# A change to a kernel

A Trainium2 kernel in raw Bass. Each change is traced through the code before it is run; then its result is given, and at the end why.

## The inputs

The reference program's inputs, by name, type and shape:

~~~text
x: float32 [16, 256, 256]
ctx_1024: float32 [16, 77, 256]
g_xattn: float32 [1]
g_ffn: float32 [1]
L0_xattn_ln1_g: float32 [256]
L0_xattn_ln1_b: float32 [256]
L0_xattn_ln2_g: float32 [256]
L0_xattn_ln2_b: float32 [256]
L0_xattn_Wq: float32 [256, 1024]
L0_xattn_Wkv: float32 [256, 2048]
L0_xattn_Wo: float32 [1024, 256]
L0_ffn_router_w: float32 [256, 16]
L0_ffn_router_bias: float32 [16]
L0_ffn_expert_gate_w: float32 [15, 256, 128]
L0_ffn_expert_up_w: float32 [15, 256, 128]
L0_ffn_expert_down_w: float32 [15, 128, 256]
L0_ffn_conv_w: float32 [128, 256, 3]
L0_ffn_shared_up_w: float32 [256, 128]
L0_ffn_shared_down_w: float32 [128, 256]
~~~

## The kernel

This version passes the check below. Parts that the changes do not touch are left out, as marked.

~~~python
from contextlib import ExitStack
from collections import namedtuple
import concourse.bass as bass
from concourse import mybir
F32 = mybir.dt.float32
F32R = mybir.dt.float32r
ACT = mybir.ActivationFunctionType
ALU = mybir.AluOpType
AX = mybir.AxisListType
P = 128
HALF = P // 2
NOWHERE = 1e9
def group(**parts):
    return namedtuple("Group", list(parts))(**parts)
def build(nc, x, ctx_in, g_xattn, g_ffn, ln1_g, ln1_b, ln2_g, ln2_b, Wq, Wkv, Wo,
          router_w, router_bias, gate_w, up_w, down_w, conv_w, sh_up, sh_down, out):
    B, SQ, D = x.shape
    SC = ctx_in.shape[1]
    INNER = Wq.shape[1]
    DH = HALF
    H = INNER // DH
    PAIRS = H // 2
    KD = D // P
    QT = SQ // P
    NT = B * QT
    SKV = SQ + SC
    SKVE = SKV + SKV % 2
    KT = [(i * P, min(P, SKV - i * P)) for i in range((SKV + P - 1) // P)]
    NKT = len(KT)
    EPS = 1e-5
    SCALE = 1.0 / float(DH) ** 0.5
    assert NKT == 3 and KD == 2 and QT == 2
    with ExitStack() as keep:
        X = keep.enter_context(nc.sbuf_tensor("X", [P, NT, D], F32))
        ident = keep.enter_context(nc.sbuf_tensor("ident", [P, P], F32))
        tanh_g = keep.enter_context(nc.sbuf_tensor("tanh_g", [P, 2], F32))
        E = router_w.shape[1]
        TILES = (2 * B * SQ + E * (P - 1)) // P
# ... lines 39 to 42 left out
        kept = routing_state(nc, keep, own)
        att = attention(nc, keep, X, ident, tanh_g, kept, x, ctx_in, g_xattn, g_ffn, ln1_g, ln1_b, ln2_g, ln2_b,
                        Wq, Wkv, Wo, router_w, router_bias, conv_w, sh_up, sh_down, slots_x, own)
        exp = experts(nc, keep, X, ident, tanh_g, kept, att, gate_w, up_w, down_w,
                      slots_x, routed_y, out, own)
# ... lines 48 to 71 stand in the diff
    def sb(name, shape, dt=F32):
        return keep.enter_context(nc.sbuf_tensor(name, shape, dt))
    def sem(name):
        return keep.enter_context(nc.semaphore(name))
    I, KS_ = s["sh_up"].shape[1], s["conv_w"].shape[2]
    assert I == P and NT * E == 512
    return group(
        I=I, KS_=KS_,
        w_cv=sb("w_cv", [P, KS_, KD, I]), w_su=sb("w_su", [P, KD, I]), w_sd=sb("w_sd", [P, D]),
# ... lines 81 to 91 left out
        conv_in=sem("conv_in"), misc_in=sem("misc_in"), route_consts=sem("route_consts"), cv_ready=sem("cv_ready"),
        scattered=[sem("scattered_first"), sem("scattered_second")])
def experts(nc, c, X, ident, tanh_g, kept, att, gate_w, up_w, down_w, slots_x, routed_y, out, s):
    B, SQ, D, KD, QT, NT, EPS, E, TILES = (
        s[n] for n in "B SQ D KD QT NT EPS E TILES".split())
    NE = gate_w.shape[0]
    I, KS_ = kept.I, kept.KS_
# ... lines 99 to 101 left out
    def sb(name, shape, dt=F32):
        return c.enter_context(nc.sbuf_tensor(name, shape, dt))
    def sem(name):
        return c.enter_context(nc.semaphore(name))
# ... lines 106 to 126 left out
    pt, ph, py = att.st[0][:, 0, 0:D], att.st[1][:, 1, 0:I], att.ov[:, 0:D]
# ... lines 128 to 141 left out
    scaled = sem("scaled")
# ... lines 143 to 155 left out
    ys_out = [sem(f"ys_out{i}") for i in range(4)]
    yg_in = [sem(f"yg_in{i}") for i in range(4)]
# ... lines 158 to 183 stand in the diff
                while when and when[0][0] <= i:
                    items.append((kind, when.pop(0)[1]))
        assert shared == B + 2
        for kind, when in (("load", loads), ("sum", sums), ("store", stores)):
            while when:
                items.append((kind, when.pop(0)[1]))
        return items
# ... lines 191 to 203 stand in the diff
            sp.dma_start(w_gu[:, :, k, 0, :], gate_w[:, rows, :].rearrange("e p i -> p e i")).then_inc(exp_in, 16)
            sp.dma_start(w_gu[:, :, k, 1, :], up_w[:, rows, :].rearrange("e p i -> p e i")).then_inc(exp_in, 16)
        sp.dma_start(w_dn[:], down_w.rearrange("e i d -> i e d")).then_inc(exp_in, 16)
        def load(i):
            sp.dma_start(xs[:, i % 4], slots_x[i * P:(i + 1) * P, :]).then_inc(xs_in[i % 4], 16)
        def first_tiles(_):
            sp.wait_ge(att.ov_full, att.N)
            sp.wait_ge(att.y_full, att.N)
            sp.wait_ge(route_exp, 4)
            for done in kept.scattered:
                sp.wait_ge(done, 16 * NT)
            for i in range(4):
                load(i)
        def tile(i):
            if i + 4 < TILES:
                sp.wait_ge(xT_full, i + 1)
                sp.wait_ge(goes_ready, i + 1)
                sp.wait_ge(expert_read, i + 1)
                load(i + 4)
        results = routed_y[0:2 * NT * P, :].rearrange("(i t p) d -> p t i d", i=2, p=P)
        rows_out = out.rearrange("b (q p) d -> p (b q) d", p=P)
        def load_results(b):
            for i in range(4):
                sp.wait_ge(ys_out[i], 4 * min(4 * (b + 1) + E, TILES))
            for t in range(QT * b, QT * (b + 1)):
                if t >= 4:
                    sp.wait_ge(final, t - 3)
                sp.dma_start(yg[:, t % 4], results[:, t]).then_inc(yg_in[t % 4], 16)
        def store(b):
# ... lines 233 to 241 stand in the diff
            if not live(i, 4, TILES)[3]:
                return
            m = i - 3
            pool.wait_ge(ey_ready, m + 1)
            pool.wait_ge(goes_ready, m + 1)
            if m:
                pool.wait_ge(carried, m)
            else:
                pool.wait_ge(pads_set, 2)
            pool.tensor_tensor(pool_carrier[:], kept.e_iota[:, 0:1], kept.e_iota[:, 0:1], ALU.add).then_inc(carried, 1)
# ... lines 252 to 259 stand in the diff
            if on[0]:
# ... lines 261 to 265 left out
                nc.scalar.activation(hT[:, i % 2, :, PAD:PAD + SQ],
                                     pts[:].rearrange("p (k t) -> p k t", k=KD), ACT.Copy).then_inc(hT_ready, 1)
# ... lines 268 to 273 left out
        def weights(tiles):
# ... lines 275 to 278 left out
        def tile(i):
            on = live(i, 4, TILES)
# ... lines 281 to 286 left out
            if on[2]:
# ... lines 288 to 291 left out
                nc.scalar.activation(heT[:, m % 2, :], ph, ACT.Copy).then_inc(heT_ready, 1)
            if on[3]:
                m = i - 3
                act.wait_ge(ey_full, m + 1)
# ... lines 296 to 303 stand in the diff
            steps[0] += 1
            ins.then_inc(weigh, 1)
            dve.wait_ge(weigh, steps[0])
# ... lines 307 to 338 stand in the diff
                    n = QT * m + t
                    last = nc.vector.scalar_tensor_tensor(X[:, n, :], pys[:, t * D:(t + 1) * D], tanh_g[:, 1:2],
                                                          X[:, n, :], ALU.mult, ALU.add)
                last.then_inc(shared_added, 1)
        def weights(tl):
            parts[0] += 1
            n = tl.stop - tl.start
            dve.wait_ge(att.h_rows, tl.stop // QT)
# ... lines 347 to 349 left out
            tt(ex[:, tl, :], kept.logits[:, tl, :], over_e(kept.best[:, tl, 0]), ALU.subtract).then_inc(ex_ready, 1)
# ... lines 351 to 365 left out
        def tile(i):
            on = live(i, 4, TILES)
# ... lines 368 to 376 left out
            if on[1]:
# ... lines 378 to 381 left out
                tt(he[:, m % 2, :], pg[m % 2][:, I:2 * I], act_e[:, m % 2, :], ALU.mult).then_inc(he_ready, 1)
        def add(t, i):
            return nc.vector.scalar_tensor_tensor(X[:, t, :], yg[:, t % 4, i, :], w_top[:, t, i:i + 1],
                                                  X[:, t, :], ALU.mult, ALU.add)
        def combine(b):
            dve.wait_ge(shared_added, b + 1)
            for t in range(QT * b, QT * (b + 1)):
                dve.wait_ge(yg_in[t % 4], 16 * (t // 4 + 1))
                add(t, 0).then_inc(first_added, 1)
# ... lines 391 to 398 stand in the diff
        def shared(i):
            on = live(i, 3, B)
            if on[0]:
# ... lines 402 to 437 left out
        def first_tiles(_):
# ... lines 439 to 442 left out
        def tile(i):
            on = live(i, 4, TILES)
# ... lines 445 to 466 left out
            if on[2]:
# ... lines 468 to 471 left out
                nc.tensor.transpose(ph, he[:, m % 2, :], ident[:]).then_inc(heT_full, 1)
            if on[3]:
# ... lines 474 to 477 left out
                    pe.wait_ge(ey_ready, m)
# ... lines 479 to 485 stand in the diff
    B, SQ, D, SC, INNER, DH, H, PAIRS, KD, QT, SKV, SKVE, KT, NKT, EPS, SCALE, NT, E, TILES = (
        s[n] for n in "B SQ D SC INNER DH H PAIRS KD QT SKV SKVE KT NKT EPS SCALE NT E TILES".split())
    N = B * PAIRS
    UNROLL = 2 * PAIRS
    LAG_S, LAG_T, LAG_AV, LAG_Y = 1, 2, 3, 3
    V_STEPS = {0: 0, 1: 1, 2: 2, 4: 3, 5: 4, 6: 5}
    CLEARED = 8
    assert TILES % CLEARED == 0
# ... lines 494 to 500 stand in the diff
        return c.enter_context(nc.semaphore(name))
    def banks(name, n):
        return [c.enter_context(nc.psum_tensor(f"{name}{i}", [P, 512], F32)) for i in range(n)]
# ... lines 504 to 518 left out
    V = sb("V", [P, NKT, INNER])
# ... lines 520 to 525 left out
    conv_raw = stage[:, 0, 0:D * kept.KS_].rearrange("p (d k) -> p d k", k=kept.KS_)
# ... lines 527 to 535 left out
    hot = sb("hot", [P, 2, QT, 2, E])
    picks = sb("picks", [P, 2, QT, E])
    seen = sb("seen", [P, 2, 3, E])
# ... lines 539 to 543 left out
    placed = sb("placed", [P, QT, 2, E])
# ... lines 545 to 551 stand in the diff
        wkv = weights.enter_context(nc.sbuf_tensor("wkv", [P, 2, KD, 2 * INNER], F32R))
        wo = weights.enter_context(nc.sbuf_tensor("wo", [P, 2, PAIRS, D], F32R))
# ... lines 554 to 580 left out
    pj_free = [sem(f"pj_free{i}") for i in range(len(pj))]
# ... lines 582 to 593 left out
    ot_lo = sem("ot_lo")
    y_full = sem("y_full")
    y_read = sem("y_read")
    h_var = sem("h_var")
    h_std = sem("h_std")
    h_rows = sem("h_rows")
# ... lines 600 to 605 left out
    slots_ready = sem("slots_ready")
# ... lines 607 to 614 stand in the diff
        if b < B:
            order += [("Q", n), ("K", n)]
        if p in V_STEPS and b < B:
            order.append(("V", len(V_STEPS) * b + V_STEPS[p]))
        if p in L_STEPS and b + 1 < B:
# ... lines 620 to 625 left out
        for kind, i in fills(n):
# ... lines 627 to 641 left out
    def pipeline(eng, step):
        def written_out(n):
            bb = n // UNROLL * 2
            step(bb, n - PAIRS * bb, lambda lag: 0 <= n - lag < N)
        for n in range(2 * UNROLL):
            written_out(n)
# ... lines 648 to 655 stand in the diff
        return not isinstance(v, int) or v >= 1
    def wo_half(i):
        return slice(i * PAIRS // 2, (i + 1) * PAIRS // 2)
# ... lines 659 to 664 left out
    def phase(bb, u, has, f):
        if (u - f) % PAIRS or not has(f):
            return None
        j = bb + (u - f) // PAIRS
        return j, ((u - f) // PAIRS) % 2
    H_COLS = ov[:, SQ:2 * SQ]
# ... lines 671 to 673 left out
    RANKS, COUNTS = ranks[:, 0:QT, :], ranks[:, QT, :]
# ... lines 675 to 702 stand in the diff
            if known(j - 1):
# ... lines 704 to 707 left out
                   ALU.subtract, ALU.mult)
# ... lines 709 to 756 stand in the diff
            then(stt(grown[:, 1], grown[:, 1], float(P), room[:], ALU.mult, ALU.subtract))
# ... lines 758 to 767 stand in the diff
            then(tt(place[:], place[:], base[:].unsqueeze(1).to_broadcast([P, QT, E]), ALU.add))
            then(tt(placed[:], hot[:, v], place[:].unsqueeze(2).to_broadcast([P, QT, 2, E]), ALU.mult))
            then(nc.vector.tensor_reduce(slot_f[:], placed[:], AX.X, ALU.add))
            nc.vector.tensor_copy(slot_i[:, v], slot_f[:]).then_inc(slots_ready, 1)
# ... lines 772 to 778 stand in the diff
            ts(h_send[:, v, :, D], h_send[:, v, :, D], float(NT * P), None, ALU.add)
# ... lines 780 to 793 stand in the diff
            nc.vector.tensor_copy(ranks[:].rearrange("p a e -> p (a e)"), ov[:, SQ:SQ + (QT + 1) * E]
# ... lines 795 to 813 stand in the diff
            pool.tensor_tensor(h_scale[:], h_now[:, :, 1], h_consts[:, 0], ALU.add
                               ).then_inc(h_std, 1)
# ... lines 816 to 822 stand in the diff
            j, v = at
            pool.wait_ge(slots_ready if i == 0 else second_ready, j + 1)
            pool.wait_ge(pool_steps, 2 * j + i + 1)
            pool.tensor_tensor(pool_route[:], h_consts[:, 0, 0:1], h_consts[:, 0, 0:1], ALU.add).then_inc(pool_steps, 1)
            for t in range(QT):
                pool.indirect_dma_start(
                    out=slots_x, out_offset=bass.IndirectOffsetOnAxis(ap=slot_i[:, v, t, i:i + 1], axis=0),
# ... lines 830 to 843 stand in the diff
                    pe.wait_ge(h_rows, j + 1)
                else:
                    pe.wait_ge(h_read, KD * j + k)
# ... lines 847 to 853 stand in the diff
            for t in range(QT):
                for k in range(KD):
# ... lines 856 to 862 stand in the diff
            nc.tensor.matmul(RANK_COLS, kept.all_ones[:], seen[:, v, 0:2, :].rearrange("p a e -> p (a e)"),
                             start=True, stop=False)
            nc.tensor.matmul(RANK_COLS, kept.tri[:], picks[:, v].rearrange("p t e -> p (t e)"),
                             start=False, stop=True)
            nc.tensor.matmul(COUNT_COLS, kept.all_ones[:], seen[:, v, 2, :], start=True, stop=True
                             ).then_inc(rank_full, 1)
    def sync(sp):
        sp.dma_start(ctx_t[0:SC, :], ctx_in[0]).then_inc(ctx_loaded, 16)
        rows = x.rearrange("b (q p) d -> p (b q) d", p=P)
        first = slice(0, 2 * QT)
        sp.dma_start(X[:, first, :], rows[:, first, :]).then_inc(x_in, 16)
        for i, v in enumerate((ln1_g, ln1_b, ln2_g, ln2_b)):
            sp.dma_start(gb[:, i, :], v.rearrange("(k p) -> p k", p=P),
                         allow_slow_non_contiguous=True).then_inc(ln_in, 16)
        pieces = [(Wq, k, 0) for k in range(KD)] + [(Wkv, k, n) for n in range(2) for k in range(KD)]
        for i, (w, k, n) in enumerate(pieces):
            if i == 2:
                sp.wait_ge(ctx_used, 1)
                sp.dma_start(ctx_t[0:SC, :], ctx_in[1]).then_inc(ctx_loaded, 16)
            if i >= 2:
                sp.wait_ge(w_lo, i - 1)
            sp.dma_start(stage[:, i % 2, :], w[k * P:(k + 1) * P, n * INNER:(n + 1) * INNER]
                         ).then_inc(w_in[i % 2], 16)
        for i in range(2):
            sp.wait_ge(w_lo, len(pieces) - 1 + i)
            sp.dma_start(wo_stage(i), Wo.rearrange("(q p) d -> p q d", p=P)[:, wo_half(i), :]
                         ).then_inc(wo_in[i], 16)
        sp.wait_ge(zeros_set, 3)
        def step(bb, u, has):
            b = bb + u // PAIRS
            if isinstance(bb, int) and bb == 0 and 1 <= u <= 3:
                part = slice(u * B // 4 * QT if u > 1 else 2 * QT, (u + 1) * B // 4 * QT)
                sp.dma_start(X[:, part, :], rows[:, part, :]).then_inc(x_rest, 16)
            if isinstance(bb, int) and bb == 0 and u < TILES // CLEARED:
                sp.dma_start(slots_x[u * CLEARED * P:(u + 1) * CLEARED * P, :].rearrange("(c p) d -> p c d", p=P),
                             zeros[:].unsqueeze(1).to_broadcast([P, CLEARED, D + 2])).then_inc(slots_clear, 16)
            if isinstance(bb, int) and bb == 0 and u == 4:
                sp.wait_ge(wo_split, 2)
                sp.dma_start(conv_raw, conv_w).then_inc(kept.conv_in, 16)
                sp.dma_start(kept.w_su[:], sh_up.rearrange("(k p) i -> p k i", p=P)).then_inc(kept.misc_in, 16)
                sp.dma_start(kept.w_sd[:], sh_down).then_inc(kept.misc_in, 16)
                sp.dma_start(kept.w_rt[:], router_w.rearrange("(k p) e -> p k e", p=P)).then_inc(kept.misc_in, 16)
                sp.dma_start(kept.bias[:], router_bias.partition_broadcast(P)).then_inc(kept.misc_in, 16)
            if u % PAIRS == 6 and exists(b + 2):
# ... lines 907 to 913 stand in the diff
        pool.memset(eps[:], EPS).then_inc(consts, 1)
# ... lines 915 to 917 left out
        pool.affine_select(out=ident[:], in_=ident[:], compare_op=ALU.not_equal, fill=1.0, base=0,
# ... lines 919 to 930 left out
        def step(bb, u, has):
# ... lines 932 to 952 left out
        def route_tables():
            pool.memset(kept.tri[:], 1.0).then_inc(kept.route_consts, 1)
            pool.memset(kept.all_ones[:], 1.0).then_inc(kept.route_consts, 1)
            pool.memset(h_consts[:, 0], EPS).then_inc(kept.route_consts, 1)
            pool.memset(h_consts[:, 1], -0.5).then_inc(kept.route_consts, 1)
            pool.memset(seen[:].rearrange("p a b e -> p (a b e)"), 0.0).then_inc(kept.route_consts, 1)
            pool.memset(pages[:].rearrange("p a e -> p (a e)"), 0.0).then_inc(kept.route_consts, 1)
            pool.memset(room[:], 0.0).then_inc(kept.route_consts, 1)
            pool.memset(base[:], 0.0).then_inc(kept.route_consts, 1)
            pool.memset(pool_route[:], 0.0).then_inc(pool_steps, 1)
            pool.iota(kept.e_iota[:], [[1, E]], base=0, channel_multiplier=0,
                      allow_small_or_imprecise_dtypes=True).then_inc(kept.route_consts, 1)
            pool.iota(kept.row_id[:], [[P, NT]], base=0, channel_multiplier=1,
                      allow_small_or_imprecise_dtypes=True).then_inc(kept.route_consts, 1)
            pool.iota(kept.own_row[:], [[P, TILES]], base=2 * NT * P, channel_multiplier=1,
                      allow_small_or_imprecise_dtypes=True).then_inc(kept.route_consts, 1)
            pool.wait_ge(kept.route_consts, 11)
            pool.affine_select(out=kept.tri[:], in_=kept.tri[:], compare_op=ALU.is_gt, fill=0.0, base=0,
# ... lines 971 to 977 stand in the diff
        hi = [wq[:, 0, k, :] for k in range(KD)] + \
             [wkv[:, 0, k, n * INNER:(n + 1) * INNER] for n in range(2) for k in range(KD)]
        for i, w in enumerate(hi):
            act.wait_ge(w_in[i % 2], 16 * (i // 2 + 1))
            nc.scalar.activation(w, stage[:, i % 2, :], ACT.Copy).then_inc(w_hi, 1)
        act.wait_ge(gate_in, 32)
        nc.scalar.activation(tanh_g[:], tanh_g[:], ACT.Tanh).then_inc(gates, 1)
        def step(bb, u, has):
            p, r = u % PAIRS, u % 2
            copy = nc.scalar.activation
# ... lines 988 to 994 left out
            if has(LAG_AV):
# ... lines 996 to 999 left out
                copy(OT_hl[:, v, 0, :], ov[:, 0:SQ], ACT.Copy).then_inc(ot_hi, 1)
            if has(0):
                n, bank, _, _ = filled("Q", PAIRS, bb, u)
                act.wait_ge(pj_full, n + 1)
                copy(Q_hl[:, r, 0, :], bank[:, 0:SQ], ACT.Copy, scale=SCALE).then_inc(q_hi, 1)
            if isinstance(bb, int) and bb == 0 and u == 2:
                for i in range(2):
                    act.wait_ge(wo_in[i], 16)
                    copy(wo[:, 0, wo_half(i), :], wo_stage(i), ACT.Copy).then_inc(wo_hi, 1)
            if has(0):
# ... lines 1010 to 1020 stand in the diff
                n, bank, free, _ = filled("V", len(V_STEPS), bb, len(V_STEPS) * (u // PAIRS) + V_STEPS[p])
                act.wait_ge(pj_full, n + 1)
                copy(V[0:kn, kt, half * 512:(half + 1) * 512], bank[0:kn, :], ACT.Copy).then_inc(free, 1)
            if has(LAG_T):
                m, v = PAIRS * bb + u - LAG_T, (u - LAG_T) % 2
# ... lines 1026 to 1032 stand in the diff
            dve.sem_inc(bank, 1)
        dve.wait_ge(tables, 1)
# ... lines 1035 to 1071 left out
        def transposed(bb, j_off, k):
            n, bank, free, _ = filled("L", KD, bb, KD * j_off + k)
# ... lines 1074 to 1078 left out
        def split_rows(bb, j_off, k, v):
            _, _, free, value = filled("L", KD, bb, KD * j_off + k)
# ... lines 1081 to 1101 left out
        def step(bb, u, has):
            b, p, r = bb + u // PAIRS, u % PAIRS, u % 2
            done = PAIRS - 1 + LAG_Y
            if (u - done - 1) % PAIRS == 0 and has(LAG_Y + 1):
# ... lines 1106 to 1111 left out
                last.then_inc(y_read, 1)
            if has(LAG_S):
                m, v = PAIRS * bb + u - LAG_S, (u - LAG_S) % 2
                for i in range(2):
                    dve.wait_ge(st_full, 2 * m + i + 1)
                    nc.vector.tensor_reduce(neg_max[:, v, 2 * i:2 * i + 2], st[i][:, :, 0:SKV], AX.X,
# ... lines 1118 to 1123 stand in the diff
                nc.vector.reciprocal(inv_sum[:, v, :], sums[:, v, :]).then_inc(inv_ready, 1)
            if has(LAG_AV):
                m, v = PAIRS * bb + u - LAG_AV, (u - LAG_AV) % 2
                dve.wait_ge(ot_hi, m + 1)
                tt(OT_hl[:, v, 1, :], ov[:, 0:SQ], OT_hl[:, v, 0, :].bitcast(F32), ALU.subtract
                   ).then_inc(ot_lo, 1)
            if has(0):
                _, bank, free, _ = filled("Q", PAIRS, bb, u)
# ... lines 1132 to 1134 left out
                                               ).then_inc(free, 1)
                _, bank, free, _ = filled("K", PAIRS, bb, u)
# ... lines 1137 to 1143 stand in the diff
                for kt in range(2):
                    dve.wait_ge(pt_full, NKT * m + kt + 1)
                    nc.vector.tensor_copy(PT[:, v, kt, :], st_bank(kt)).then_inc(pt_lo, 1)
# ... lines 1147 to 1157 stand in the diff
            for k in range(KD):
                for i, (a, r) in enumerate(((0, 0), (0, 1), (1, 0))):
# ... lines 1160 to 1162 left out
        def transposes(bb, j_off, k):
            pe.wait_ge(rows_ready, bb + j_off + 1)
            _, bank, free, value = filled("L", KD, bb, KD * j_off + k)
# ... lines 1166 to 1168 left out
            nc.tensor.transpose(bank[:, SQ:SKV], z[0:SC, QT, k * P:(k + 1) * P],
                                ident[0:SC, 0:SC]).then_inc(pj_full, 1)
        def step(bb, u, has):
# ... lines 1172 to 1186 left out
            if has(LAG_S):
                m, r = PAIRS * bb + u - LAG_S, (u - LAG_S) % 2
                _, _, kfree, kvalue = filled("K", PAIRS, bb, u - LAG_S)
# ... lines 1190 to 1202 left out
            if has(LAG_AV):
# ... lines 1204 to 1208 left out
                if q % (PAIRS // 2) == 0:
                    last_v = len(V_STEPS) * ((u - LAG_AV) // PAIRS) + NKT * part + NKT - 1
                    _, _, vfree, vvalue = filled("V", len(V_STEPS), bb, last_v)
# ... lines 1212 to 1221 left out
            if has(0):
# ... lines 1223 to 1226 left out
                _, bank, free, value = filled("Q", PAIRS, bb, u)
# ... lines 1228 to 1231 left out
                    pe.wait_ge(w_lo, 2 * KD)
                _, bank, free, value = filled("K", PAIRS, bb, u)
# ... lines 1234 to 1255 stand in the diff
                turned(1)
            if p in V_STEPS and has(0):
# ... lines 1258 to 1261 left out
                _, bank, free, value = filled("V", len(V_STEPS), bb, len(V_STEPS) * (u // PAIRS) + V_STEPS[p])
# ... lines 1263 to 1265 left out
            if has(LAG_T):
# ... lines 1267 to 1277 stand in the diff
                    for i, (a, r_) in enumerate(((0, 0), (0, 1), (1, 0))):
# ... lines 1279 to 1282 left out
        pe.wait_ge(tables, 1)
# ... lines 1284 to 1302 stand in the diff
        "L0_xattn_ln2_b", "L0_xattn_Wq", "L0_xattn_Wkv", "L0_xattn_Wo", "L0_ffn_router_w",
# ... lines 1304 to 1316 left out
~~~

## The check

Each version is built for the chip and then run in the instruction-level simulator with its race detector on. The run must end, and the outputs must be finite and agree with the reference within bounds. A version can fail by a data race, a semaphore race, a deadlock, NaN or inf, wrong values, a read of memory that it has not written, or a refusal by the build. The simulator fills memory that was never written with NaN and refuses most reads of bytes that still belong to an earlier tile.

## Change 1, to the kernel above

~~~diff
--- before.py
+++ after.py
@@ -48,24 +48,19 @@
         block = keep.enter_context(nc.Block())
         @block.sync
         def _(sp):
-            att.sync(sp)
-            exp.sync(sp)
+            exp.sync(sp, att.sync(sp))
         @block.gpsimd
         def _(pool):
-            att.gpsimd(pool)
-            exp.gpsimd(pool)
+            exp.gpsimd(pool, att.gpsimd(pool))
         @block.scalar
         def _(act):
-            att.scalar(act)
-            exp.scalar(act)
+            exp.scalar(act, att.scalar(act))
         @block.vector
         def _(dve):
-            att.vector(dve)
-            exp.vector(dve)
+            exp.vector(dve, att.vector(dve))
         @block.tensor
         def _(pe):
-            att.tensor(pe)
-            exp.tensor(pe)
+            exp.tensor(pe, att.tensor(pe))
 def routing_state(nc, keep, s):
     B, D, SQ, KD, QT, NT, E = (s[n] for n in "B D SQ KD QT NT E".split())
     U32 = mybir.dt.uint32
@@ -158,26 +153,30 @@
     first_added = sem("first_added")
     final = sem("final")
     stored = sem("stored")
-    EARLY = 7
+    EARLY = 9
     LAST = TILES + 3
+    WEIGHED = QT * (B - 2)
     def plan():
-        routes = list(range(att.first_route, att.last_route + 1))
-        after_shared = {0: 2, 1: 2, 2: 3, 3: 2, 4: 2}
+        steps = list(range(att.N, att.last_step + 1))
+        goes_along = (1, 1, 2, 1, 2, 2, 3, 4, 4)
         items = []
         for i in range(EARLY):
-            items.append(("shared", i))
-            for _ in range(after_shared.get(i, 0)):
-                items.append(("route", routes.pop(0)))
-            if i == 0:
-                items.append(("weights", slice(0, NT - QT)))
-        assert not routes
-        items.append(("weights", slice(NT - QT, NT)))
+            for _ in range(goes_along[i]):
+                items.append(("attend", steps.pop(0)))
+            if i == 2:
+                items.append(("weights", slice(0, WEIGHED)))
+            items += [("shared", i), ("gate", i)]
+        assert not steps
+        items.append(("weights", slice(WEIGHED, NT)))
         shared = EARLY
         loads, sums, stores = ([(4 * b + 20 + n, b) for b in range(B)] for n in (6, 9, 11))
         items.append(("first_tiles", 0))
         for i in range(LAST):
             items.append(("tile", i))
-            if i % 7 == 6 and shared < B + 2:
+            if i % 8 == 0 and EARLY + i // 8 == shared:
+                if i:
+                    items.append(("gate", shared - 1))
+            if i % 8 == 7 and shared < B + 2:
                 items.append(("shared", shared))
                 shared += 1
             for kind, when in (("load", loads), ("store", stores), ("sum", sums)):
@@ -191,13 +190,13 @@
     ORDER = plan()
     def live(i, lags, count):
         return [0 <= i - n < count for n in range(lags)]
-    def follow(eng, route, does):
+    def follow(attend, does):
         for kind, i in ORDER:
-            if kind == "route":
-                route(eng, i)
+            if kind == "attend":
+                attend(i)
             elif kind in does:
                 does[kind](i)
-    def sync(sp):
+    def sync(sp, attend):
         sp.wait_ge(att.pj_full, att.fills)
         for k in range(KD):
             rows = slice(k * P, (k + 1) * P)
@@ -233,9 +232,9 @@
             for t in range(QT * b, QT * (b + 1)):
                 sp.wait_ge(final, t + 1)
                 sp.dma_start(rows_out[:, t, :], X[:, t, :]).then_inc(stored, 16)
-        follow(sp, att.route_sync, {"first_tiles": first_tiles, "tile": tile, "load": load_results, "store": store})
+        follow(attend, {"first_tiles": first_tiles, "tile": tile, "load": load_results, "store": store})
         sp.wait_ge(stored, 16 * NT)
-    def gpsimd(pool):
+    def gpsimd(pool, attend):
         pool.memset(hT[:].rearrange("p a k t -> p (a k) t")[:, :, 0:PAD], 0.0).then_inc(pads_set, 1)
         pool.memset(pool_carrier[:], 0.0).then_inc(pads_set, 1)
         def tile(i):
@@ -252,8 +251,8 @@
             pool.indirect_dma_start(
                 out=routed_y, out_offset=bass.IndirectOffsetOnAxis(ap=goes_to[:, m % 8:m % 8 + 1], axis=0),
                 in_=ys[:, m % 4, :], in_offset=None).then_inc(ys_out[m % 4], 16)
-        follow(pool, att.route_gpsimd, {"tile": tile})
-    def scalar(act):
+        follow(attend, {"tile": tile})
+    def scalar(act, attend):
         parts = [0]
         def shared(i):
             on = live(i, 3, B)
@@ -296,8 +295,8 @@
                 if m >= 4:
                     act.wait_ge(ys_out[m % 4], 16 * (m // 4))
                 nc.scalar.activation(ys[:, m % 4, :], py, ACT.Copy).then_inc(ey_ready, 1)
-        follow(act, att.route_scalar, {"shared": shared, "weights": weights, "tile": tile})
-    def vector(dve):
+        follow(attend, {"shared": shared, "weights": weights, "tile": tile})
+    def vector(dve, attend):
         tt, ts = nc.vector.tensor_tensor, nc.vector.tensor_scalar
         steps, parts = [0], [0]
         def then(ins):
@@ -307,32 +306,33 @@
         def rows(b):
             if b >= 2:
                 dve.wait_ge(t_full, b - 1)
+            if b >= B - 2:
+                dve.wait_ge(att.h_rows, b + 1)
             for t in range(QT):
                 n = QT * b + t
                 last = ts(h_row[:, b % 2, t, :], X[:, n, :], kept.h_mv[:, n, 0:1], kept.h_rstd[:, n:n + 1],
                           ALU.subtract, ALU.mult)
             last.then_inc(h_ready, 1)
         def shared(i):
+            if i == 0:
+                dve.wait_ge(att.h_rows, B - 2)
+                rows(0)
+            if i + 1 < B:
+                rows(i + 1)
+        def gate(i):
             on = live(i, 3, B)
-            if i == 0:
-                dve.wait_ge(att.y_read, B)
-                dve.wait_ge(att.h_rows, B - 1)
-                rows(0)
-                rows(1)
             if on[1]:
                 m = i - 1
                 dve.wait_ge(silu_done, m + 1)
                 if m >= 2:
                     dve.wait_ge(down_full, m - 1)
                 tt(gated[:, m % 2, :], pgs[:, SQ:2 * SQ], act_sh[:, m % 2, :], ALU.mult).then_inc(gated_ready, 1)
+            if on[2]:
+                m = i - 2
                 for t in range(QT):
                     n = QT * m + t
                     last = ts(X[:, n, :], X[:, n, :], x_mul[:, n:n + 1], x_add[:, n:n + 1], ALU.mult, ALU.add)
                 last.then_inc(scaled, 1)
-            if 1 <= i and i + 1 < B:
-                rows(i + 1)
-            if on[2]:
-                m = i - 2
                 dve.wait_ge(down_full, m + 1)
                 dve.wait_ge(scaled, m + 1)
                 for t in range(QT):
@@ -391,8 +391,8 @@
             for t in range(QT * b, QT * (b + 1)):
                 dve.wait_ge(first_added, t + 1)
                 add(t, 1).then_inc(final, 1)
-        follow(dve, att.route_vector, {"shared": shared, "weights": weights, "tile": tile, "sum": combine})
-    def tensor(pe):
+        follow(attend, {"shared": shared, "gate": gate, "weights": weights, "tile": tile, "sum": combine})
+    def tensor(pe, attend):
         for i, free in enumerate(att.pj_free):
             last = max(n for n in range(att.fills) if n % len(att.pj) == i)
             pe.wait_ge(free, last // len(att.pj) + 2)
@@ -479,7 +479,7 @@
                 nc.tensor.matmul(py, heT[:, m % 2, :],
                                  w_dn[:, bass.ds(e, 1), :].rearrange("p a d -> p (a d)"),
                                  start=True, stop=True).then_inc(ey_full, 1)
-        follow(pe, att.route_tensor, {"shared": shared, "first_tiles": first_tiles, "tile": tile})
+        follow(attend, {"shared": shared, "first_tiles": first_tiles, "tile": tile})
     return group(sync=sync, gpsimd=gpsimd, scalar=scalar, vector=vector, tensor=tensor)
 def attention(nc, c, X, ident, tanh_g, kept, x, ctx_in, g_xattn, g_ffn, ln1_g, ln1_b, ln2_g, ln2_b,
               Wq, Wkv, Wo, router_w, router_bias, conv_w, sh_up, sh_down, slots_x, s):
@@ -494,7 +494,7 @@
     U32 = mybir.dt.uint32
     I32 = mybir.dt.int32
     NE = E - 1
-    L_STEPS = {3: 0, 4: 1}
+    L_STEPS = {4: 0, 5: 1}
     def sb(name, shape, dt=F32):
         return c.enter_context(nc.sbuf_tensor(name, shape, dt))
     def sem(name):
@@ -545,7 +545,7 @@
     ranks = sb("ranks", [P, 3, E])
     slot_f = sb("slot_f", [P, QT, 2])
     slot_i = sb("slot_i", [P, 2, QT, 2], U32)
-    route_carrier = sb("route_carrier", [P, 1])
+    route_carrier = sb("route_carrier", [P, 3])
     pool_route = sb("pool_route", [P, 1])
     with ExitStack() as weights:
         wq = weights.enter_context(nc.sbuf_tensor("wq", [P, 2, KD, INNER], F32R))
@@ -607,8 +607,9 @@
     second_ready = sem("second_ready")
     pool_steps = sem("pool_steps")
     cv_full = sem("cv_full")
-    route_in = {f: sem(f"route_in{f}") for f in (12, 17, 18, 20, 21, 22)}
-    CHAIN = {12: 1, 17: 2, 18: 4, 20: 7, 21: 7, 22: 1}
+    STATS, VAR, ROWS, TURN, LOGITS, PICK, RANK, PAGES, SLOTS, SECOND = 13, 14, 16, 17, 19, 22, 22, 23, 26, 27
+    route_in = {f: sem(f"route_in{f}") for f in (STATS, LOGITS, PICK, PAGES, SLOTS, SECOND)}
+    CHAIN = {STATS: 1, LOGITS: 1, PICK: 6, PAGES: 7, SLOTS: 7, SECOND: 1}
     def fills(n):
         b, p = divmod(n, PAIRS)
         order = []
@@ -648,8 +649,9 @@
         with eng.Fori(0, (N - 3 * UNROLL) // UNROLL) as i:
             for u in range(UNROLL):
                 step(2 * i + 4, u, lambda lag: True)
-        for n in range(N - UNROLL, N + LAG_Y + 2):
+        for n in range(N - UNROLL, N):
             written_out(n)
+        return written_out
     def exists(b):
         return not isinstance(b, int) or b < B
     def known(v):
@@ -675,28 +677,28 @@
     def route_vector(dve, bb, u, has):
         tt, ts, stt = nc.vector.tensor_tensor, nc.vector.tensor_scalar, nc.vector.scalar_tensor_tensor
         def chain(f, j):
-            i = [f == 17]
+            i = [0]
             def then(ins):
                 i[0] += 1
                 ins.then_inc(route_in[f], 1)
                 dve.wait_ge(route_in[f], CHAIN[f] * j + i[0])
             return then
-        def hold():
-            nc.vector.memset(route_carrier[:], 0.0)
-        at = phase(bb, u, has, 12)
+        def hold(i):
+            nc.vector.memset(route_carrier[:, i:i + 1], 0.0)
+        at = phase(bb, u, has, STATS)
         if at:
             j, v = at
-            then = chain(12, j)
+            then = chain(STATS, j)
             dve.wait_ge(y_read, j + 1)
-            hold()
+            hold(0)
             for t in range(QT):
                 last = nc.vector.bn_stats(h_stats[:, t, :], one_tile(X, QT * j + t))
             then(last)
-            hold()
+            hold(0)
             for t in range(QT):
                 last = nc.vector.bn_aggr(h_now[:, t, :], h_stats[:, t, :])
             last.then_inc(h_var, 1)
-        at = phase(bb, u, has, 14)
+        at = phase(bb, u, has, ROWS)
         if at:
             j, v = at
             dve.wait_ge(h_std, 2 * j + 2)
@@ -709,48 +711,37 @@
             nc.vector.tensor_copy(tiles_of(kept.h_mv, j), h_now[:])
             nc.vector.tensor_copy(tiles_of(kept.h_rstd, j), h_scale[:])
             nc.vector.tensor_copy(h_send[:, v, :, D], tiles_of(kept.row_id, j)).then_inc(h_rows, 1)
-        at = phase(bb, u, has, 17)
+        at = phase(bb, u, has, PICK)
         if at:
             j, v = at
-            then = chain(17, j)
-            dve.wait_ge(route_in[17], CHAIN[17] * j + 1)
-            hold()
+            then = chain(PICK, j)
+            dve.wait_ge(route_in[LOGITS], j + 1)
+            hold(1)
             for t in range(QT):
                 last = nc.vector.max(top[:, t, :], logit[:, t, :])
             then(last)
-            hold()
+            hold(1)
             for t in range(QT):
                 last = nc.vector.max_index(index[:, t, :], top[:, t, :], logit[:, t, :])
-            last.then_inc(route_in[18], 1)
-        at = phase(bb, u, has, 18)
-        if at:
-            j, v = at
-            i = [1]
-            def then(ins):
-                i[0] += 1
-                ins.then_inc(route_in[18], 1)
-                dve.wait_ge(route_in[18], CHAIN[18] * j + i[0])
-            dve.wait_ge(route_in[18], CHAIN[18] * j + 1)
+            then(last)
             nc.vector.tensor_copy(tiles_of(kept.logits, j), logit[:])
             nc.vector.tensor_copy(tiles_of(kept.best, j), top[:, :, 0:2])
             then(nc.vector.tensor_copy(tiles_of(kept.choice, j), index[:, :, 0:2]))
             then(tt(hot[:, v], kept.e_iota[:].unsqueeze(1).unsqueeze(1).to_broadcast([P, QT, 2, E]),
                     tiles_of(kept.choice, j).unsqueeze(3).to_broadcast([P, QT, 2, E]), ALU.is_equal))
             nc.vector.tensor_copy(seen[:, v, 0, :], seen[:, 1 - v, 2, :])
-            tt(picks[:, v], hot[:, v, :, 0, :], hot[:, v, :, 1, :], ALU.add).then_inc(route_in[18], 1)
-            dve.wait_ge(route_in[18], CHAIN[18] * j + 4)
-            tt(seen[:, v, 1, :], seen[:, 1 - v, 2, :], picks[:, v, 0, :], ALU.add).then_inc(route_in[22], 1)
-            dve.wait_ge(route_in[22], CHAIN[22] * j + 1)
+            then(tt(picks[:, v], hot[:, v, :, 0, :], hot[:, v, :, 1, :], ALU.add))
+            then(tt(seen[:, v, 1, :], seen[:, 1 - v, 2, :], picks[:, v, 0, :], ALU.add))
             tt(seen[:, v, 2, :], seen[:, v, 1, :], picks[:, v, 1, :], ALU.add).then_inc(picks_ready, 1)
-        at = phase(bb, u, has, 20)
+        at = phase(bb, u, has, PAGES)
         if at:
             j, v = at
-            then = chain(20, j)
+            then = chain(PAGES, j)
             dve.wait_ge(ranks_read, j + 1)
             tt(grown[:, 0], COUNTS, room[:], ALU.is_gt)
             then(stt(grown[:, 1], COUNTS, float(-P), room[:], ALU.add, ALU.is_gt))
             then(tt(grown[:, 0], grown[:, 0], grown[:, 1], ALU.add))
-            hold()
+            hold(2)
             then(nc.vector.tensor_tensor_scan(pages[:, v], kept.all_ones[:, 0:E], grown[:, 0],
                                               pages[:, 1 - v, E - 1:E], ALU.mult, ALU.add))
             then(tt(grown[:, 1], pages[:, v], grown[:, 0], ALU.subtract))
@@ -758,10 +749,10 @@
             then(tt(grown[:, 2], grown[:, 1], base[:], ALU.subtract))
             then(tt(place[:], RANKS,
                     room[:].unsqueeze(1).to_broadcast([P, QT, E]), ALU.is_ge))
-        at = phase(bb, u, has, 21)
+        at = phase(bb, u, has, SLOTS)
         if at:
             j, v = at
-            then = chain(21, j)
+            then = chain(SLOTS, j)
             ts(h_send[:].bitcast(I32)[:, v, :, D + 1], tiles_of(kept.choice, j)[:, :, 0], float(NE - 1), None, ALU.min)
             then(tt(place[:], place[:], grown[:, 2].unsqueeze(1).to_broadcast([P, QT, E]), ALU.mult))
             then(tt(place[:], place[:], RANKS, ALU.add))
@@ -772,7 +763,7 @@
             stt(room[:], grown[:, 0], float(P), room[:], ALU.mult, ALU.add)
             then(stt(grown[:, 3], grown[:, 0], 0.0, grown[:, 2], ALU.is_gt, ALU.mult))
             then(tt(base[:], base[:], grown[:, 3], ALU.add))
-        at = phase(bb, u, has, 23)
+        at = phase(bb, u, has, SECOND)
         if at:
             j, v = at
             dve.wait_ge(kept.scattered[0], 32 * (j + 1))
@@ -780,14 +771,14 @@
             ts(h_send[:].bitcast(I32)[:, v, :, D + 1], tiles_of(kept.choice, j)[:, :, 1], float(NE - 1), None,
                ALU.min).then_inc(second_ready, 1)
     def route_vector_reads(dve, bb, u, has):
-        at = phase(bb, u, has, 17)
+        at = phase(bb, u, has, LOGITS)
         if at:
             j, v = at
             dve.wait_ge(logits_full, j + 1)
             nc.vector.tensor_tensor(logit[:], LOGIT_COLS.rearrange("p (t e) -> p t e", t=QT),
                                     kept.bias[:].unsqueeze(1).to_broadcast([P, QT, E]), ALU.add
-                                    ).then_inc(route_in[17], 1)
-        at = phase(bb, u, has, 19)
+                                    ).then_inc(route_in[LOGITS], 1)
+        at = phase(bb, u, has, RANK)
         if at:
             j, v = at
             dve.wait_ge(rank_full, j + 1)
@@ -795,19 +786,19 @@
                                   ).then_inc(ranks_read, 1)
     def route_columns_free(pe, bb, u, has):
         for k in range(KD):
-            at = phase(bb, u, has, 16 + k)
+            at = phase(bb, u, has, TURN + k + 1)
             if at:
                 pe.wait_ge(h_read, KD * at[0] + k + 1)
-        at = phase(bb, u, has, 18)
+        at = phase(bb, u, has, LOGITS + 1)
         if at:
-            pe.wait_ge(route_in[17], CHAIN[17] * at[0] + 1)
-        at = phase(bb, u, has, 20)
+            pe.wait_ge(route_in[LOGITS], at[0] + 1)
+        at = phase(bb, u, has, RANK + 1)
         if at:
             pe.wait_ge(ranks_read, at[0] + 1)
         if isinstance(bb, int) and bb == 0 and 7 <= u < 7 + kept.KS_:
             pe.wait_ge(kept.cv_ready, u - 6)
     def route_pool(pool, bb, u, has):
-        at = phase(bb, u, has, 13)
+        at = phase(bb, u, has, VAR)
         if at:
             j, v = at
             pool.wait_ge(h_var, j + 1)
@@ -816,7 +807,7 @@
             pool.wait_ge(h_std, 2 * j + 1)
             pool.tensor_tensor(h_scale[:], h_scale[:], h_consts[:, 1], ALU.pow
                                ).then_inc(h_std, 1)
-        for i, f in enumerate((22, 23)):
+        for i, f in enumerate((SLOTS, SECOND)):
             at = phase(bb, u, has, f)
             if not at:
                 continue
@@ -830,14 +821,14 @@
                     in_=h_send[:, v, t, :], in_offset=None).then_inc(kept.scattered[i], 16)
     def route_scalar(act, bb, u, has):
         for k in range(KD):
-            at = phase(bb, u, has, 15 + k)
+            at = phase(bb, u, has, TURN + k)
             if at:
                 j, v = at
                 act.wait_ge(h_full, KD * j + k + 1)
                 nc.scalar.activation(h_turned[:, k, :], H_COLS, ACT.Copy).then_inc(h_read, 1)
     def route_tensor(pe, bb, u, has):
         for k in range(KD):
-            at = phase(bb, u, has, 15 + k)
+            at = phase(bb, u, has, TURN + k)
             if at:
                 j, v = at
                 if k == 0:
@@ -847,7 +838,7 @@
                 for t in range(QT):
                     last = nc.tensor.transpose(H_COLS[:, t * P:(t + 1) * P], h_send[:, v, t, k * P:(k + 1) * P], ident[:])
                 last.then_inc(h_full, 1)
-        at = phase(bb, u, has, 17)
+        at = phase(bb, u, has, LOGITS)
         if at:
             j, v = at
             pe.wait_ge(h_read, KD * j + KD)
@@ -856,7 +847,7 @@
                     last = nc.tensor.matmul(LOGIT_COLS[:, t * E:(t + 1) * E], h_turned[:, k, t * P:(t + 1) * P],
                                             kept.w_rt[:, k, :], start=(k == 0), stop=(k == KD - 1))
             last.then_inc(logits_full, 1)
-        at = phase(bb, u, has, 19)
+        at = phase(bb, u, has, RANK)
         if at:
             j, v = at
             pe.wait_ge(picks_ready, j + 1)
@@ -907,7 +898,7 @@
                 sp.wait_ge(ctx_used, b + 2)
                 sp.dma_start(ctx_t[0:SC, :], ctx_in[bass.ds(b + 2, 1)].rearrange("a s d -> (a s) d")
                              ).then_inc(ctx_loaded, 16)
-        pipeline(sp, step)
+        return pipeline(sp, step)
     def gpsimd(pool):
         pool.memset(ident[:], 0.0).then_inc(consts, 1)
         pool.memset(neg_half[:], -0.5).then_inc(consts, 1)
@@ -971,7 +962,7 @@
                                pattern=[[1, P]], channel_multiplier=-1).then_inc(kept.route_consts, 1)
         inv_std(0, 0, QT + 1)
         inv_std(0, 1, QT)
-        pipeline(pool, step)
+        return pipeline(pool, step)
     def scalar(act):
         act.dma_start(tanh_g[:, 0:1], g_xattn.partition_broadcast(P)).then_inc(gate_in, 16)
         act.dma_start(tanh_g[:, 1:2], g_ffn.partition_broadcast(P)).then_inc(gate_in, 16)
@@ -1010,11 +1001,6 @@
                 n, bank, _, _ = filled("K", PAIRS, bb, u)
                 act.wait_ge(pj_full, n + 1)
                 copy(K_hl[:, r, 0, :], bank[:, 0:SKVE], ACT.Copy).then_inc(k_hi, 1)
-            if isinstance(bb, int) and bb == 0 and 6 <= u < 6 + kept.KS_:
-                act.wait_ge(cv_full, u - 5)
-                copy(kept.w_cv[:, u - 6], H_COLS.rearrange("p (k i) -> p k i", k=KD), ACT.Copy
-                     ).then_inc(kept.cv_ready, 1)
-            route_scalar(act, bb, u, has)
             if p in V_STEPS and has(0):
                 kt, half = V_STEPS[p] % NKT, V_STEPS[p] // NKT
                 kn = KT[kt][1]
@@ -1026,7 +1012,12 @@
                 kn = KT[2][1]
                 act.wait_ge(pt_full, NKT * m + 3)
                 copy(PT[0:kn, v, 2, :], st_bank(2)[0:kn, :], ACT.Copy).then_inc(pt_hi, 1)
-        pipeline(act, step)
+            if isinstance(bb, int) and bb == 0 and 6 <= u < 6 + kept.KS_:
+                act.wait_ge(cv_full, u - 5)
+                copy(kept.w_cv[:, u - 6], H_COLS.rearrange("p (k i) -> p k i", k=KD), ACT.Copy
+                     ).then_inc(kept.cv_ready, 1)
+            route_scalar(act, bb, u, has)
+        return pipeline(act, step)
     def vector(dve):
         tt = nc.vector.tensor_tensor
         for bank in pj_free:
@@ -1118,6 +1109,10 @@
                                             ALU.max, negate=True).then_inc(maxed, 1)
             if exists(b + 1) and exists(b) and p < 3:
                 layer_norm(b + 1, p)
+            if isinstance(bb, int) and bb == 0 and u == 12:
+                dve.wait_ge(kept.route_consts, 12)
+                dve.wait_ge(kept.misc_in, 16 * 4)
+            route_vector(dve, bb, u, has)
             if has(LAG_S):
                 m, v = PAIRS * bb + u - LAG_S, (u - LAG_S) % 2
                 dve.wait_ge(exped, 4 * m + 4)
@@ -1137,7 +1132,6 @@
                 dve.wait_ge(k_hi, PAIRS * bb + u + 1)
                 tt(K_hl[:, r, 1, :], bank[:, 0:SKVE], K_hl[:, r, 0, :].bitcast(F32), ALU.subtract
                    ).then_inc(free, 1)
-            route_vector_reads(dve, bb, u, has)
             next_rows = p in L_STEPS and exists(b + 1) and exists(b)
             if has(LAG_T):
                 m, v = PAIRS * bb + u - LAG_T, (u - LAG_T) % 2
@@ -1147,11 +1141,8 @@
             if next_rows:
                 transposed(bb, u // PAIRS + 1, L_STEPS[p])
                 split_rows(bb, u // PAIRS + 1, L_STEPS[p], (u // PAIRS + 1) % 2)
-            if isinstance(bb, int) and bb == 0 and u == 12:
-                dve.wait_ge(kept.route_consts, 12)
-                dve.wait_ge(kept.misc_in, 16 * 4)
-            route_vector(dve, bb, u, has)
-        pipeline(dve, step)
+            route_vector_reads(dve, bb, u, has)
+        return pipeline(dve, step)
     def tensor(pe):
         mm = nc.tensor.matmul
         def split3(out, lhs, rhs):
@@ -1234,22 +1225,6 @@
                 pe.wait_ge(free, value)
                 split3(bank[:, 0:SKVE], lambda a, k: wkv[:, a, k, p * P:(p + 1) * P],
                        lambda a, k: lT[:, w, a, k, :]).then_inc(pj_full, 1)
-            turns_conv = isinstance(bb, int) and bb == 0 and 6 <= u < 6 + kept.KS_
-            if (turns_conv or any(phase(bb, u, has, f) for f in (15, 16, 17, 19))) and has(LAG_AV):
-                pe.wait_ge(ot_lo, PAIRS * bb + u - LAG_AV + 1)
-            if turns_conv:
-                if u == 6:
-                    pe.wait_ge(kept.conv_in, 16)
-                else:
-                    pe.wait_ge(kept.cv_ready, u - 6)
-                for k in range(KD):
-                    last = nc.tensor.transpose(H_COLS[:, k * P:(k + 1) * P], conv_raw[:, k * P:(k + 1) * P, u - 6], ident[:])
-                last.then_inc(cv_full, 1)
-            if isinstance(bb, int) and bb == 0 and u == 15:
-                pe.wait_ge(kept.cv_ready, kept.KS_)
-                pe.wait_ge(kept.misc_in, 16 * 4)
-                pe.wait_ge(kept.route_consts, 12)
-            route_tensor(pe, bb, u, has)
             if has(LAG_T):
                 pe.wait_ge(normed, 4 * (PAIRS * bb + u - LAG_T + 1))
                 turned(0)
@@ -1267,11 +1242,26 @@
                 turned(2)
             if p in L_STEPS and exists(b + 1) and exists(b):
                 transposes(bb, u // PAIRS + 1, L_STEPS[p])
+            turns_conv = isinstance(bb, int) and bb == 0 and 6 <= u < 6 + kept.KS_
+            if has(LAG_Y):
+                pe.wait_ge(ot_lo, PAIRS * bb + u - LAG_Y + 1)
+            if turns_conv:
+                if u == 6:
+                    pe.wait_ge(kept.conv_in, 16)
+                else:
+                    pe.wait_ge(kept.cv_ready, u - 6)
+                for k in range(KD):
+                    last = nc.tensor.transpose(H_COLS[:, k * P:(k + 1) * P], conv_raw[:, k * P:(k + 1) * P, u - 6], ident[:])
+                last.then_inc(cv_full, 1)
+            if isinstance(bb, int) and bb == 0 and u == 15:
+                pe.wait_ge(kept.cv_ready, kept.KS_)
+                pe.wait_ge(kept.misc_in, 16 * 4)
+                pe.wait_ge(kept.route_consts, 12)
+            route_tensor(pe, bb, u, has)
             if has(LAG_Y):
                 m, v, q = PAIRS * bb + u - LAG_Y, (u - LAG_Y) % 2, (u - LAG_Y) % PAIRS
                 if q == 0 and known(bb + (u - LAG_Y) // PAIRS):
                     pe.wait_ge(y_read, bb + (u - LAG_Y) // PAIRS)
-                pe.wait_ge(ot_lo, m + 1)
                 if isinstance(m, int) and m == 0:
                     pe.wait_ge(wo_split, 2)
                 for t in range(QT):
@@ -1284,19 +1274,11 @@
         pe.wait_ge(consts, 5)
         for k in range(KD):
             transposes(0, 0, k)
-        pipeline(pe, step)
-    def after(eng, route, n):
-        bb = n // UNROLL * 2
-        route(eng, bb, n - PAIRS * bb, lambda lag: 0 <= n - lag < N)
+        return pipeline(pe, step)
     return group(
         sync=sync, gpsimd=gpsimd, scalar=scalar, vector=vector, tensor=tensor,
-        route_sync=lambda sp, n: None,
-        route_gpsimd=lambda pool, n: after(pool, route_pool, n),
-        route_scalar=lambda act, n: after(act, route_scalar, n),
-        route_vector=lambda dve, n: (after(dve, route_vector_reads, n), after(dve, route_vector, n)),
-        route_tensor=lambda pe, n: after(pe, route_tensor, n),
         V=V, pj=pj, st=st, ov=ov, yb=yb, N=N, fills=total,
-        first_route=N + LAG_Y + 2, last_route=PAIRS * (B - 1) + 23, pj_free=pj_free,
+        last_step=PAIRS * (B - 1) + SECOND, pj_free=pj_free,
         pj_full=pj_full, ov_full=ov_full, y_full=y_full, y_read=y_read, exped=exped, pt_lo=pt_lo, pt_hi=pt_hi,
         ot_lo=ot_lo, h_rows=h_rows, slots_clear=slots_clear)
 _INS = ["x", "ctx_1024", "g_xattn", "g_ffn", "L0_xattn_ln1_g", "L0_xattn_ln1_b", "L0_xattn_ln2_g",
~~~

### Trace

**1. Hunks in order.**
- Engine bodies: `exp.*` now receives what `att.*` returns.
- Plan: `EARLY` 7→9, `goes_along`, `WEIGHED`; new "attend" and "gate" items.
- `follow`: calls `attend(i)`.
- DVE: `shared` splits into `shared` and `gate`. The wait on `att.y_read` goes, and the scaling of `X` moves to `on[2]`.
- Attention: `L_STEPS` becomes 4, 5. `route_carrier` gets three columns. Phases are renamed, and `CHAIN` and `route_in` are rekeyed.
- `pipeline` stops at N and returns `written_out`.
- Step bodies: routing on ACT and PE moves late; on DVE it moves before the `exped` wait, with its PSUM reads last. PE waits `ot_lo` before routing.
- Export: `last_step`; the `route_*` lambdas go.

**2. Sizes.** Two halves of 512 give `INNER` 1024, so `PAIRS` is 8. B=16, E=16, TILES=80 fits `NT * E == 512`, `TILES % CLEARED == 0` and clears at u=0..9; lines 39 to 42 are left out, so these are the working values. N is 128. The written steps are 0..31, the loop covers 32..111, and the tail 112..127.

**3. Does the plan consume every step?** `last_step` = 8·15+27 = 147, so steps 128..147 are 20 items. `goes_along` sums to 1+1+2+1+2+2+3+4+4 = 20, so `assert not steps` holds. The later shared items 9..17 come at tiles 7, 15, ..., 71, giving `shared` = 18 = B+2. Gates 9..17 come at tiles 8..72. At tile 80, 9+10 = 19 is not 18, so no gate repeats. At tile 0 `if i:` suppresses a second gate 8.

**4. Are whole steps safe past 132?** Step 147 gives bb=18, u=3. For SECOND, (3−27)%8 = 0 and has(27) tests 120 < 128, so j = 18−3 = 15, v = 1. Step 128 has bb=16, u=0, and `has(0)` and `exists(b)` are false. The printed attention branches are guarded by `has`, `exists` or `bb == 0`. In the loop at bb=4, u=3, SECOND gives j=1, following j=0 at n=27. Indices agree.

**5. Chain counts.** PICK calls `then` on max, max_index, choice, hot, picks and seen row 1: six, equal to `CHAIN[PICK]`. The logits read increments `route_in[LOGITS]` once and PICK waits j+1. `picks_ready` is a separate increment on the last add. STATS has one. PAGES and SLOTS keep their bodies. All these increments come from DVE, in order, so no other incrementer can satisfy a wait.

**6. Does `hold(i)` still separate or race?** Columns 0, 1 and 2 belong to STATS, PICK and PAGES. Within STATS and PICK the two memsets of a column have `then(last)` between them. Between batches each phase starts with a wait on a later increment (`y_read`, `route_in[LOGITS]`, `ranks_read`). Closed.

**7. Same-step waits, for a cycle.**
- n=22: DVE runs PICK, then waits `exped`. PE RANK waits `picks_ready`, which DVE gives without needing PE RANK. DVE reads `rank_full` at the end of its step. PAGES at 23 waits `ranks_read`, already issued.
- n=17: PE transposes after V, T and L work. ACT reads it last in its step, and PE frees it at 18 through `h_read`.
- n=26 and 27: the pool scatters at SLOTS, and DVE waits `scattered[0]` one step later.
- PE's early `ot_lo` wait needs DVE's LAG_AV block, which sits before DVE's PSUM reads. LAG_Y and LAG_AV are both 3, so the threshold is the same.

No cycle.

**8. The `ov` bank.** `H_COLS` shares a bank with `ov[:, 0:SQ]`. PE waits `ot_lo`, which follows `ot_hi`, before its routing write, so ACT and DVE have finished reading. At the tail, batch 14 has LOGITS at 131 and RANK at 134, which waits `picks_ready` after the logits read. TURN for batch 15 at 137 waits `h_rows` 16, issued after `ranks_read` 15. Those orders hold even if the frees are not called there.

**9. L fills.** At p=4 the order is Q, K, V, L in `fills` and also in PE, since `transposes` follows V. At p=3 only Q and K remain. The period stays 24 fills. DVE consumes K before L. `layer_norm` runs at p<3, so its rows precede the transposes at 4 and 5, and DVE's `transposed` wait precedes the next `layer_norm`.

**10. Single and double buffers with longer lags.** `h_send[v]` is written at 16+8j and its second scatter is issued at 27+8j; the reuse at 32+8j is behind the `known(j - 1)` block, whose body is left out. `hot`, `grown`, `place` and `slot_i` are consumed by 27+8j, before PICK at 30+8j overwrites anything needed.

**11. Data of the shared expert.** rows(0) waits `h_rows` 14, met at n=120. rows(14) and rows(15) wait 15 and 16, issued at n=128 and n=136. `weights` over tiles 0..27 uses picks through batch 13, at n=126. gate(2) first scales tiles 0 and 1, after that `weights`. The last gate to need tiles 28..31 follows the second `weights`. rows(b) reads `X` at shared(b−1) (rows(0) at shared(0)), before its scaling in gate(b+2).

**12. Shared/gate waits.** DVE gate(i) wants `silu_done` i and `down_full` i−1, which ACT and PE give in shared(i). PE shared(i) wants `h_ready` i+1 from DVE shared(i−1). Combine for batch 15 comes after gate(17). No cycle among printed lines.

**13. What did `att.y_read, B` also order?** It put every `h_ready`, and so PE's shared writes, after DVE's last read of `yb` at n=131. Now shared(0) and shared(1) precede steps 130 and 131. If `pgs` or `pts` were `yb`, they would collide; if `pys` is, its first write is shared(2), placed just after 131. Placement alone does not order PE against DVE; the PE body (402 to 437) and the names (106 to 126) are left out. `y_read` is still exported, so an unseen wait is possible.

**14. Space reuse.** Closed stack `weights` may lend its bytes to expert buffers. `w_gu` is guarded by `pj_full`, and `xs` by `ov_full` and `y_full`. The `hT` pad memset formerly followed `second_ready` 14 from step 127; now it follows `h_var` 15 from step 125. Whether `hT` or `h_row` lies on `wq`, `wkv` or `wo` is not printed.

**15. Weighing.** Every printed count, phase and wait agrees, and the placement of shared(2) right after step 131 suits a late use of `yb`. The riskiest new access is PE's first down projection against DVE's read of the last `y`, with the early `hT` writes next. No printed line closes either, and none shows an overlap. A pass is forecast; the competing outcome is a data race.

Verdict before the run: it passes the check (chance of passing: 60 in 100).

### Result

The version passed the check. It also gave the right result on a Trainium2 chip.

## Why change 1 passed

A near version failed with a data race:

~~~text
RaceCondition: Single-core race (core 0)
READ(X) without proper synchronization with prior op WRITE(X) which is DVE instruction #2667, but this READ is only synchronized with DVE instructions through #2663.
Prior Instruction I-7826 : DVE TensorScalarPtr out=[dt.float32@X_set+7680:[[8192, 128], [1, 256]]] in=[dt.float32@X_set+7680:[[8192, 128], [1, 256]], dt.float32@x_mul_set+30:[[32, 128], [1, 1]], dt.float32@x_add_set+30:[[32, 128], [1, 1]]] op0=AluOpType.mult reverse0=False op1=AluOpType.add reverse1=False apply_transpose=False is_tensor_scalar_addr=False is_scalar_tensor_tensor=False is_tensor_tensor_scan=False negate_second_output=False 
[cut]
~~~

From that version to this one:

~~~diff
--- before.py
+++ after.py
@@ -174,6 +174,7 @@
         for i in range(LAST):
             items.append(("tile", i))
-            if i % 8 == 0 and EARLY < shared:
-                items.append(("gate", shared - 1))
+            if i % 8 == 0 and EARLY + i // 8 == shared:
+                if i:
+                    items.append(("gate", shared - 1))
             if i % 8 == 7 and shared < B + 2:
                 items.append(("shared", shared))
~~~

The fragile place is how often each gate is issued. `gate(i)` changes `X` in place, so a repeat scales a batch twice.

The message gives `X` a row of 8192 = 32 × 256 and names element 7680 = 30 × 256 with `x_mul_set+30`: tile 30, the first of batch 15, which `gate(17)` handles (m = 15).

With `EARLY = 9`, gates 9 to 17 fall at tiles 8 to 72. The near condition `EARLY < shared` stays true at tile 80 (9 < 18), where `LAST` = 83 (with the trace's `TILES` = 80) still reaches, so `gate(17)` is issued again. Its `dve.wait_ge(scaled, m + 1)` asks for 16, which the first call already gave. The following `scalar_tensor_tensor` then reads `X` behind a wait that its own rescale need not have met. That this is the pair is likely, since the cut message does not name the reader.

The deciding rule comes from the code and the message: a wait orders a read behind a write only if its count cannot be met before that write has completed. The VectorE page likewise says that program order does not make a same-engine read-after-write safe.

This version asks `EARLY + i // 8 == shared`: at tile 80, 19 is not 18, and at tile 0 `if i:` stops a second gate 8. In the earlier kernel the scaling sat inside `shared`, issued once each under `shared < B + 2`.

The trace in hindsight. Step 3 decided it: it lists gates 9 to 17 at tiles 8 to 72 and tests tile 80, "19 is not 18, so no gate repeats", which is exactly where the near version broke. The trace did not say what a repeat would do: the second `scaled` wait for 16 would already be met.

Step 2's sizes rested partly on left-out lines; the message's stride confirms 32 tiles of 256, but not `TILES` = 80: the printed expression alone gives 79, which `assert TILES % CLEARED == 0` would refuse, so the left-out lines must change it. Steps 13 and 14 left doubts on `yb` and on the bytes under `hT`, resting on unseen names and the unseen PE body. The clean simulator run shows no race there in this build; whether unseen lines order these accesses or their bytes do not overlap remains unknown, and the right chip result does not settle it.

To carry over. When an in-place update moves into its own scheduled item, count its issues through the last trip of the plan, beyond the point where its companion item stops. A repeat finds its absolute semaphore waits already met.
